# Two-layer cross-attention transformer with mixture-of-experts and gated feed-forward layers

A Trainium2 kernel in raw Bass, and a series of changes to it. Each change is traced through the code, then its result is given.

The kernel runs in phases, and in each phase printed here every engine has its own instruction stream; counting semaphores, raised with `then_inc` and awaited through `after`, order the streams against each other. In the attention and expert phases `pipelined` gives each stage a lag: in step s a stage with lag L handles tile s-L, the stages run in list order, the first and last steps are unrolled, and a `Fori` loop covers the middle. In `layer1_phase` there are 16 tiles of 128 rows; PE transposes and multiplies into PSUM, ACT and DVE copy the results out, GPSIMD and SP handle helper arithmetic and loads and stores. The PSUM tensor `pg` is reused within each step by `transpose_attn`, `transpose_x` and `make_kv`, and `ph` by `project`, `make_q` and `transpose_q`. Many SBUF buffers have two slots indexed by the tile's parity, so a stage also waits until the slot's reader of two tiles ago is done.

## The inputs

The reference program's inputs, by name, type and shape:

~~~text
x: float32 [32, 64, 512]
ctx_4096: float32 [32, 64, 512]
L0_xattn_Wq: float32 [64, 64]
L0_xattn_bq: float32 [64]
L0_xattn_Wk: float32 [64, 64]
L0_xattn_bk: float32 [64]
L0_xattn_Wv: float32 [64, 64]
L0_xattn_bv: float32 [64]
L0_xattn_Wo: float32 [64, 64]
L0_xattn_bo: float32 [64]
L0_ffn_W_gate: float32 [512, 8]
L0_ffn_b_gate: float32 [8]
L0_ffn_W_e: float32 [8, 512, 512]
L0_ffn_b_e: float32 [8, 512]
L1_xattn_Wq: float32 [512, 512]
L1_xattn_Wk: float32 [512, 128]
L1_xattn_Wv: float32 [512, 128]
L1_xattn_Wo: float32 [512, 512]
L1_ffn_w_gate: float32 [1376, 512]
L1_ffn_b_gate: float32 [1376]
L1_ffn_w_up: float32 [1376, 512]
L1_ffn_b_up: float32 [1376]
L1_ffn_w_down: float32 [512, 1376]
L1_ffn_b_down: float32 [512]
~~~

## The kernel

This version passes the check below. Parts that the changes do not touch are left out, as marked.

~~~python
import concourse.bass as bass
from concourse import mybir
from contextlib import ExitStack
F32 = mybir.dt.float32
F32R = mybir.dt.float32r
BF16 = mybir.dt.bfloat16
I32 = mybir.dt.int32
U32 = mybir.dt.uint32
ALU = mybir.AluOpType
ACT = mybir.ActivationFunctionType
AX = mybir.AxisListType
P = 128
BATCH, SEQ, DIM = 32, 64, 512
TILES = BATCH * SEQ // P
KD = DIM // P
EPS = 1e-5
H0 = 8
LH = DIM // H0
SCALE0 = LH ** -0.5
EXPERTS = 8
EW = KD * DIM
REGION = BATCH * SEQ + P
BLOCKS = 2 * TILES + EXPERTS - 1
KVH, GROUP, HD = 8, 4, 16
SCALE1 = HD ** -0.5
INTER = 1376
NI = -(-INTER // P)
TG = 4
def after(eng, *counts, tick):
    for n, (sem, value) in enumerate(counts):
        if not isinstance(value, int):
            eng.wait_ge(sem, value)
            if n == len(counts) - 1 or eng.engine == mybir.EngineType.SP:
                eng.sem_inc(tick, 1)
        elif value > 0:
            eng.wait_ge(sem, value)
def slot_full(t, par):
    return 16 * (t // 2 + 1) if isinstance(t, int) else t * 8 + (16 - 8 * par)
def upto(t, tiles):
    return min(t, tiles) if isinstance(t, int) else t
def pipelined(eng, tiles, stages):
    last_lag = max(lag for _, lag in stages)
    first = last_lag + 2 + last_lag % 2
    until = first + (tiles - first) // 2 * 2
    def peeled(s):
        for stage, lag in stages:
            if 0 <= s - lag < tiles:
                stage(s - lag, (s - lag) % 2)
    for s in range(first):
        peeled(s)
    with eng.Fori(first // 2, until // 2) as i:
        for odd in range(2):
            for stage, lag in stages:
                stage(2 * i + (odd - lag), (odd - lag) % 2)
    for s in range(until, tiles + last_lag):
        peeled(s)
class Ctx:
# ... lines 58 to 60 left out
    def sb(self, name, shape, dt=F32):
        return self.stack.enter_context(self.nc.sbuf_tensor(self.prefix + name, shape, dt))
    def pb(self, name):
        return self.stack.enter_context(self.nc.psum_tensor(self.prefix + name, [P, 512], F32))
    def sem(self, name):
        self.sems.append(self.stack.enter_context(self.nc.semaphore(self.prefix + name)))
# ... lines 67 to 70 left out
            def _(pool):
                numbers = sorted(s.num for s in self.sems)
                first = 0
                for n in range(1, len(numbers) + 1):
                    if n == len(numbers) or numbers[n] != numbers[n - 1] + 1:
                        pool.sem_clear(range(numbers[first], numbers[n - 1] + 1))
                        first = n
def block_diagonal(ap):
    return ap[0:64, 0:64], ap[64:128, 64:128]
def layer0_phase(nc, shared, a):
    with ExitStack() as stack:
# ... lines 82 to 116 left out
        po = stack.enter_context(nc.psum_tensor("a_po", [P, 2, 512], F32))
        N_CONST = 13
# ... lines 119 to 231 left out
        def _(act):
            act.wait_ge(consts_loaded, loaded_consts[0])
            act.wait_ge(made_const, N_CONST)
            def keep_v(t, p):
                after(act, (v_made, t + 1), (o_made, t - 1), tick=act_tick)
                act.activation(v[:, p, :, 0:LH], pv[:, :].rearrange("p (h l) -> p h l", h=H0), ACT.Identity, bias=bv[:, 0:1]).then_inc(v_kept, 1)
            def norm_x(t, p):
                after(act, (rs_ready, t + 1), (q_made, t - 1), tick=act_tick)
                act.activation(xn[:, p, :], x_in[:, p, :], ACT.Identity, scale=rstd[:, p, 0:1], bias=rstd[:, p, 1:2]).then_inc(xn_ready, 1)
            def norm_x1(t, p):
                after(act, (rs2_ready, t + 1), (xt_made, t - 1), (scattered[p], 2 * slot_full(t, p) - 32), tick=act_tick)
                act.activation(xn2[:, p, :], x_res[:, p, :], ACT.Identity, scale=rstd2[:, p, 0:1], bias=rstd2[:, p, 1:2]).then_inc(xn2_ready, 1)
            def exponent(t, p):
                after(act, (s_shifted, t + 1), tick=act_tick)
                act.activation(score[:, p, :], score[:, p, :], ACT.Exp, scale=SCALE0).then_inc(exp_done, 1)
            def keep_probT(t, p):
                after(act, (pt_made, t + 1), (o_made, t - 1), tick=act_tick)
                act.activation(probT[:, p, :], pt[:, :], ACT.Copy).then_inc(pt_kept, 1)
            def keep_xT(t, p):
                after(act, (xt_made, t + 1), (l_made, t - 1), tick=act_tick)
                act.activation(xT[:, p, :], pt[:, :], ACT.Copy).then_inc(xt_kept, 1)
            def high_part(t, p):
                after(act, (w_loaded[p], slot_full(t, p)), tick=act_tick)
                act.activation(shared["w_hi"][:, bass.ds(1024 * t, 1024)], wstage[:, p, :], ACT.Copy).then_inc(w_hi, 1)
            pipelined(act, TILES, [(keep_xT, 4), (keep_probT, 2), (keep_v, 1), (norm_x, 0), (norm_x1, 3), (exponent, 1), (high_part, 1)])
        @block.tensor
        def _(pe):
# ... lines 259 to 265 left out
            def make_v(t, p):
                after(pe, (v_kept, t), tick=pe_tick)
                pe.matmul(pv[:, :], wv[:, :], ctx_in[:, p, :], start=True, stop=True).then_inc(v_made, 1)
            def make_q(t, p):
                after(pe, (xn_ready, t + 1), (k_kept, t + 1), tick=pe_tick)
                for j in range(4):
# ... lines 272 to 281 left out
            def transpose_probs(t, p):
                after(pe, (exp_done, t + 1), (xt_kept, t - 1), tick=pe_tick)
                for j in range(4):
                    mm = pe.transpose(pt[:, P * j:P * j + P], score[:, p, P * j:P * j + P], ident[:, :])
                mm.then_inc(pt_made, 1)
            def make_attn(t, p):
# ... lines 288 to 293 left out
                mm.then_inc(o_made, 1)
            def project(t, p):
                after(pe, (o_kept, t + 1), (x1_ready, t), tick=pe_tick)
                pe.matmul(py[:, :], wo[:, :], attn[:, p, :], start=True, stop=True).then_inc(y_made, 1)
            def transpose_x(t, p):
                after(pe, (xn2_ready, t + 1), (pt_kept, upto(t + 2, TILES)), tick=pe_tick)
                for j in range(4):
                    mm = pe.transpose(pt[:, P * j:P * j + P], xn2[:, p, P * j:P * j + P], ident[:, :])
                mm.then_inc(xt_made, 1)
# ... lines 303 to 315 left out
        def _(dve):
# ... lines 317 to 324 left out
            def by_chunk(ap):
                return ap.rearrange("p (j o) -> p j o", j=4)
# ... lines 327 to 332 left out
            bk4, bq4 = (b[:, :, :].rearrange("p (x a) o -> p x (a o)", x=1).to_broadcast([P, 4, P]) for b in (bk, bq))
            def max_scores(t, p):
                after(dve, (s_made, t + 1), tick=dve_tick)
                dve.tensor_reduce(smax[:, p, :], ps[:, :].rearrange("p (g e) -> p g e", g=8), AX.X, ALU.max).then_inc(max_step, 1)
            def shift_scores(t, p):
                after(dve, (pt_made, t - 1), (max_step, t + 1), tick=dve_tick)
                peak = smax[:, p, :].rearrange("p (g x) -> p g x", x=1).to_broadcast([P, 8, 64])
                dve.tensor_tensor(score[:, p, :].rearrange("p (g e) -> p g e", g=8), ps[:, :].rearrange("p (g e) -> p g e", g=8), peak, ALU.subtract).then_inc(s_shifted, 1)
            def heads():
                return po[:, :, 0:260].rearrange("p b (h l) -> p b h l", h=4)
            def invert_sums(t, p):
                after(dve, (o_made, t + 1), tick=dve_tick)
                dve.reciprocal(rsum[:, p, :, :], heads()[:, :, :, 64:65]).then_inc(sum_step, 1)
            def keep_attn(t, p):
                after(dve, (y_made, t - 1), (sum_step, t + 1), tick=dve_tick)
                dve.tensor_tensor(attn[:, p, :].rearrange("p (b h l) -> p b h l", b=2, h=4), heads()[:, :, :, 0:64],
                                  rsum[:, p, :, :].to_broadcast([P, 2, 4, 64]), ALU.mult).then_inc(o_kept, 1)
# ... lines 350 to 428 left out
def expert_phase(nc, shared, b_e):
    with ExitStack() as stack:
# ... lines 431 to 439 left out
        biased_made, result_made = sem("biased_made"), sem("result_made")
        sp_tick, act_tick, pe_tick, dve_tick = (sem(e + "_tick") for e in ("sp", "act", "pe", "dve"))
        w_hi, w_lo, table = shared["w_hi"], shared["w_lo"], shared["table"]
        y_v = shared["ys"].rearrange("(b p) h -> b p h", p=P)
# ... lines 444 to 446 left out
        def _(sp):
            def load(b, p):
                row = sp.value_load(table[0:1, 0, bass.ds(b, 1)], min_val=0, max_val=EXPERTS * REGION - P)
                after(sp, (t_made, b - 1), tick=sp_tick)
                sp.dma_start(rows[:, p, :], shared["xs"][bass.ds(row, P), :]).then_inc(rows_loaded[p], 16)
                if isinstance(b, int) and b == 1:
                    sp.dma_start(bias[:, :], b_e.rearrange("e h -> (e h)").partition_broadcast(P)).then_inc(bias_loaded, 16)
            def store(b, p):
                after(sp, (result_made, b + 1), tick=sp_tick)
                sp.dma_start(y_v[b, :, :], result[:, p, :]).then_inc(stored[p], 16)
            pipelined(sp, BLOCKS, [(load, 0), (store, 3)])
            for i in range(2):
                sp.wait_ge(stored[i], 16 * ((BLOCKS + 1 - i) // 2))
        @block.gpsimd
        def _(pool):
            identity(pool, ident, zeroed, ident_made)
        @block.tensor
        def _(pe):
            pe.wait_ge(ident_made, 1)
            def transpose_rows(b, p):
                after(pe, (rows_loaded[p], slot_full(b, p)), (lo_kept, b - 1), tick=pe_tick)
                for k in range(KD):
                    mm = pe.transpose(pt[p][:, P * k:P * k + P], rows[:, p, P * k:P * k + P], ident[:, :])
                mm.then_inc(t_made, 1)
            def multiply(b, p):
                at = pe.value_load(table[0:1, 1, bass.ds(b, 1)], min_val=0, max_val=(EXPERTS - 1) * DIM)
                after(pe, (hi_kept, b + 1), (lo_kept, b + 1), (biased_made, b - 1), tick=pe_tick)
                for k in range(KD):
                    hi, lo = rowsT_hi[:, p, P * k:P * k + P], rowsT_lo[:, p, P * k:P * k + P]
                    cols = bass.ds(at * KD + k * DIM, DIM)
                    pe.matmul(py[p][:, :], hi, w_hi[:, cols], start=k == 0, stop=False)
                    pe.matmul(py[p][:, :], hi, w_lo[:, cols], start=False, stop=False)
                    mm = pe.matmul(py[p][:, :], lo, w_hi[:, cols], start=False, stop=k == KD - 1)
                mm.then_inc(y_made, 1)
            pipelined(pe, BLOCKS, [(transpose_rows, 0), (multiply, 1)])
        @block.scalar
        def _(act):
            def keep_high(b, p):
                after(act, (t_made, b + 1), (y_made, b - 1), tick=act_tick)
                act.activation(rowsT_hi[:, p, :], pt[p][:, :], ACT.Copy).then_inc(hi_kept, 1)
            def rectify(b, p):
                after(act, (biased_made, b + 1), (stored[p], slot_full(b, p) - 16), tick=act_tick)
                act.activation(result[:, p, :], biased[:, p, :], ACT.Relu, scale=0.5).then_inc(result_made, 1)
            pipelined(act, BLOCKS, [(keep_high, 0), (rectify, 1)])
        @block.vector
        def _(dve):
            dve.wait_ge(bias_loaded, 16)
            def keep_low(b, p):
                after(dve, (hi_kept, b + 1), (y_made, b - 1), tick=dve_tick)
                dve.tensor_tensor(rowsT_lo[:, p, :], pt[p][:, :], rowsT_hi[:, p, :].bitcast(F32), ALU.subtract).then_inc(lo_kept, 1)
            def add_bias(b, p):
                at = dve.value_load(table[0:1, 1, bass.ds(b, 1)], min_val=0, max_val=(EXPERTS - 1) * DIM)
                after(dve, (y_made, b + 1), (result_made, b - 1), tick=dve_tick)
                dve.tensor_tensor(biased[:, p, :], py[p][:, :], bias[:, bass.ds(at, DIM)], ALU.add).then_inc(biased_made, 1)
            pipelined(dve, BLOCKS, [(keep_low, 0), (add_bias, 1)])
GUC = 2 * KD * INTER // TILES
def layer1_phase(nc, shared, a):
    with ExitStack() as stack:
# ... lines 505 to 520 left out
        names = ("zeroed const_made weights_loaded proj_hi_made proj_lo_made gu_hi gu_lo x2_added x2_ready stat_step mv_ready rs_step "
                 "rs_ready xn_ready xt_made xhi_kept xlo_kept q_made q_kept kv_made kt_kept v_kept keys_ready s_made max_step "
                 "q_rows_kept qt_made s_shifted exp_done pt_made pt_kept o_made sum_step o_kept at_made ahi_kept alo_kept w_made x3_ready yat_ready")
        (zeroed, const_made, weights_loaded, proj_hi_made, proj_lo_made, gu_hi, gu_lo, x2_added, x2_ready, stat_step, mv_ready, rs_step,
         rs_ready, xn_ready, xt_made, xhi_kept, xlo_kept, q_made, q_kept, kv_made, kt_kept, v_kept, keys_ready, s_made, max_step,
         q_rows_kept, qt_made, s_shifted, exp_done, pt_made, pt_kept, o_made, sum_step, o_kept, at_made, ahi_kept, alo_kept, w_made, x3_ready,
         yat_ready) = (sem(n) for n in names.split())
        stat3_step, mv3_ready, rs3_step, rs3_ready, n_ready = (sem(n) for n in ("stat3_step", "mv3_ready", "rs3_step", "rs3_ready", "n_ready"))
        n_stored = [sem(f"n_stored{i}") for i in range(2)]
        proj_loaded = [sem(f"proj_loaded{i}") for i in range(4)]
        x1_loaded, ctx_loaded, y_loaded, gu_loaded, x2_stored, x2_loaded, x3_stored = (
            [sem(f"{n}{i}") for i in range(2)] for n in ("x1_loaded", "ctx_loaded", "y_loaded", "gu_loaded", "x2_stored", "x2_loaded", "x3_stored"))
        sp_tick, act_tick, pool_tick, pe_tick, dve_tick = (sem(e + "_tick") for e in ("sp", "act", "pool", "pe", "dve"))
        N_CONST = 6
        stack.callback(c.clear)
# ... lines 536 to 539 left out
        def _(sp):
# ... lines 541 to 548 left out
            def load_x1(t, p):
                after(sp, (xn_ready, t - 1), (x2_stored[p], slot_full(t, p) - 16), tick=sp_tick)
                sp.dma_start(x_in[:, p, :], shared["x1"][t, :, :]).then_inc(x1_loaded[p], 16)
            def load_ctx(t, p):
# ... lines 553 to 568 left out
            def store_norm(t, p):
                after(sp, (n_ready, t + 1), tick=sp_tick)
                sp.dma_start(shared["n3"][t, :, :], n_out[:, p, :]).then_inc(n_stored[p], 16)
            pipelined(sp, TILES, [(load_ctx, 1), (load_gate_up, 1), (store_x2, 2), (store_x3, 5), (store_norm, 5), (load_x2, 3), (load_x1, 0)])
            for i in range(2):
                sp.wait_ge(n_stored[i], 8 * TILES)
                sp.wait_ge(x3_stored[i], 8 * TILES)
        @block.gpsimd
        def _(pool):
# ... lines 578 to 610 left out
            def scale_x2(t, p):
                after(pool, (mv_ready, t + 1), (xn_ready, t - 1), tick=pool_tick)
                inverse_deviation(t, mv[:, p, :], rstd[:, p, :], rs_step, rs_ready)
            def scale_x3(t, p):
                after(pool, (mv3_ready, t + 1), (n_ready, t - 1), tick=pool_tick)
                inverse_deviation(t, mv3[:, p, :], rstd3[:, p, :], rs3_step, rs3_ready)
            def spread_keys(t, p):
                after(pool, (kt_kept, t + 1), (s_made, 4 * t - 4), tick=pool_tick)
                for b in range(2):
                    pool.tensor_tensor(keys[:, p, b, :].rearrange("p (h e) -> p h e", h=KVH),
                                       kT[:, p, 64 * b:64 * b + 64].rearrange("p (x e) -> p x e", x=1).to_broadcast([P, KVH, 64]),
                                       own_head[:, :].rearrange("p (h x) -> p h x", x=1).to_broadcast([P, KVH, 64]), ALU.mult).then_inc(keys_ready, 1)
            def low_part(t, p):
                after(pool, (gu_hi, t + 1), tick=pool_tick)
                dst = bass.ds(GUC * t, GUC)
                pool.tensor_tensor(shared["gu_lo"][:, dst], stage[:, p, 0:GUC], shared["gu_hi"][:, dst].bitcast(F32), ALU.subtract).then_inc(gu_lo, 1)
            pipelined(pool, TILES, [(add_first, 1), (scale_x2, 1), (scale_x3, 4), (gather, 0), (low_part, 2), (spread_keys, 2)])
        @block.scalar
        def _(act):
            for n in range(4):
                act.wait_ge(proj_loaded[n], 16)
                act.activation(proj_hi[:, n // 2, 1024 * (n % 2):1024 * (n % 2) + 1024], stage[:, n % 2, :], ACT.Copy).then_inc(proj_hi_made, 1)
            def keep_kT(t, p):
                after(act, (kv_made, t + 1), (keys_ready, 2 * t - 2), tick=act_tick)
                act.activation(kT[:, p, :], pg[:, 0:P], ACT.Copy).then_inc(kt_kept, 1)
            def norm_x(t, p):
                after(act, (rs_ready, t + 1), (xt_made, t - 1), tick=act_tick)
                act.activation(xn[:, p, :], x_in[:, p, :], ACT.Identity, scale=rstd[:, p, 0:1], bias=rstd[:, p, 1:2]).then_inc(xn_ready, 1)
            def norm_x3(t, p):
                after(act, (rs3_ready, t + 1), (n_stored[p], slot_full(t, p) - 16), tick=act_tick)
                act.activation(n_out[:, p, :], x_out[:, p, :], ACT.Identity, scale=rstd3[:, p, 0:1], bias=rstd3[:, p, 1:2]).then_inc(n_ready, 1)
            def keep_high_x(t, p):
                after(act, (xt_made, t + 1), (q_made, t - 1), tick=act_tick)
                act.activation(xT_hi[:, p, :], pg[:, :], ACT.Copy).then_inc(xhi_kept, 1)
            def keep_q_rows(t, p):
                after(act, (q_made, t + 1), (qt_made, t - 1), tick=act_tick)
                act.activation(q_rows[:, p, :], ph[:, :], ACT.Copy).then_inc(q_rows_kept, 1)
            def keep_q(t, p):
                after(act, (qt_made, t + 1), (s_made, 4 * t - 4), tick=act_tick)
                act.activation(qT[:, p, :].rearrange("p (b g q) -> p g b q", b=2, g=GROUP),
                               ph[:, :].rearrange("p (g b q) -> p g b q", g=GROUP, b=2), ACT.Copy).then_inc(q_kept, 1)
            def exponent(i):
                def stage_(t, p):
                    after(act, (s_shifted, 4 * t + i + 1), tick=act_tick)
                    act.activation(score[:, i % 2, :], score[:, i % 2, :], ACT.Exp, scale=SCALE1).then_inc(exp_done, 1)
                return stage_
            def keep_probT(i):
                def stage_(t, p):
                    after(act, (pt_made, 4 * t + i + 1), (o_made, 4 * t + i - 1), tick=act_tick)
                    act.activation(probT[:, i % 2, :], pt[i % 2][:, :], ACT.Copy).then_inc(pt_kept, 1)
                return stage_
            def keep_high_attn(t, p):
                after(act, (at_made, t + 1), (w_made, t - 1), tick=act_tick)
                act.activation(aT_hi[:, p, :].rearrange("p (g b q) -> p b g q", g=GROUP, b=2),
                               pg[:, :].rearrange("p (b g q) -> p b g q", b=2, g=GROUP), ACT.Copy).then_inc(ahi_kept, 1)
            def high_part(t, p):
                after(act, (gu_loaded[p], slot_full(t, p)), tick=act_tick)
                act.activation(shared["gu_hi"][:, bass.ds(GUC * t, GUC)], stage[:, p, 0:GUC], ACT.Copy).then_inc(gu_hi, 1)
            pipelined(act, TILES, [(keep_high_attn, 4), (exponent(0), 3), (exponent(1), 3), (keep_high_x, 2), (keep_probT(0), 3),
                                   (exponent(2), 3), (keep_probT(1), 3), (exponent(3), 3), (keep_kT, 2), (keep_probT(2), 3), (norm_x3, 4),
                                   (keep_probT(3), 3), (norm_x, 1), (keep_q_rows, 2), (high_part, 1), (keep_q, 2)])
        @block.tensor
        def _(pe):
            pe.wait_ge(const_made, N_CONST)
            pe.wait_ge(weights_loaded, 32)
            pe.wait_ge(proj_lo_made, 4)
            def transpose_x(t, p):
                after(pe, (ahi_kept, t - 1), (alo_kept, t - 1), (kt_kept, t), (v_kept, 4 * t), (xn_ready, t + 1), tick=pe_tick)
                for k in range(KD):
                    mm = pe.transpose(pg[:, P * k:P * k + P], xn[:, p, P * k:P * k + P], ident[:, :])
                mm.then_inc(xt_made, 1)
            def make_q(t, p):
                after(pe, (xhi_kept, t + 1), (xlo_kept, t + 1), (x3_ready, t - 1), tick=pe_tick)
                for k in range(KD):
                    hi, lo = xT_hi[:, p, P * k:P * k + P], xT_lo[:, p, P * k:P * k + P]
                    cols = slice(DIM * k, DIM * k + DIM)
                    pe.matmul(ph[:, :], hi, proj_hi[:, 0, cols], start=k == 0, stop=False)
                    pe.matmul(ph[:, :], hi, proj_lo[:, 0, cols], start=False, stop=False)
                    mm = pe.matmul(ph[:, :], lo, proj_hi[:, 0, cols], start=False, stop=k == KD - 1)
                mm.then_inc(q_made, 1)
            def transpose_q(t, p):
                after(pe, (q_rows_kept, t + 1), tick=pe_tick)
                for g in range(GROUP):
                    mm = pe.transpose(ph[:, P * g:P * g + P], q_rows[:, p, P * g:P * g + P], ident[:, :])
                mm.then_inc(qt_made, 1)
            def make_kv(t, p):
                after(pe, (ctx_loaded[p], slot_full(t, p)), (xhi_kept, t + 1), (xlo_kept, t + 1), tick=pe_tick)
                rows = ctxT[:, p, :].rearrange("p (k n) -> p k n", k=KD)
                for k in range(KD):
                    pe.matmul(pg[:, 0:P], wk[:, k, :], rows[:, k, :], start=k == 0, stop=k == KD - 1)
                for k in range(KD):
                    mm = pe.matmul(pg[:, P:2 * P], rows[:, k, :], wv[:, k, :], start=k == 0, stop=k == KD - 1)
                mm.then_inc(kv_made, 1)
            def scores(i):
                def stage_(t, p):
                    after(pe, (q_kept, t + 1), (keys_ready, 2 * t + 2), (s_shifted, 4 * t + i - 1), tick=pe_tick)
                    pe.matmul(ps[i % 2][:, :], qT[:, p, P * i:P * i + P], keys[:, p, i // 2, :], start=True, stop=True).then_inc(s_made, 1)
                return stage_
            def transpose_probs(i):
                def stage_(t, p):
                    after(pe, (exp_done, 4 * t + i + 1), (pt_kept, 4 * t + i - 1), tick=pe_tick)
                    for j in range(4):
                        mm = pe.transpose(pt[i % 2][:, P * j:P * j + P], score[:, i % 2, P * j:P * j + P], ident[:, :])
                    mm.then_inc(pt_made, 1)
                return stage_
            def attend(i):
                def stage_(t, p):
                    b = i // 2
                    after(pe, (pt_kept, 4 * t + i + 1), (o_kept, 2 * t + b - 1), tick=pe_tick)
                    for j in range(4):
                        at = 136 * (i % 2) + 34 * j
                        mm = pe.matmul(po[b][:, at:at + 34], probT[:, i % 2, P * j:P * j + P],
                                       values[:, p, b, j, :, :].rearrange("p r d -> p (r d)"), start=True, stop=True)
                    mm.then_inc(o_made, 1)
                return stage_
            def transpose_attn(t, p):
                after(pe, (o_kept, 2 * t + 2), (kt_kept, upto(t + 2, TILES)), (v_kept, 4 * upto(t + 2, TILES)), tick=pe_tick)
                for i in range(4):
                    mm = pe.transpose(pg[:, P * i:P * i + P], attn[:, p, P * i:P * i + P], ident[:, :])
                mm.then_inc(at_made, 1)
            def project(t, p):
                after(pe, (ahi_kept, t + 1), (alo_kept, t + 1), (q_kept, upto(t + 2, TILES)), tick=pe_tick)
                for g in range(GROUP):
                    hi, lo = aT_hi[:, p, P * g:P * g + P], aT_lo[:, p, P * g:P * g + P]
                    cols = slice(DIM * g, DIM * g + DIM)
                    pe.matmul(ph[:, :], hi, proj_hi[:, 1, cols], start=g == 0, stop=False)
                    pe.matmul(ph[:, :], hi, proj_lo[:, 1, cols], start=False, stop=False)
                    mm = pe.matmul(ph[:, :], lo, proj_hi[:, 1, cols], start=False, stop=g == GROUP - 1)
                mm.then_inc(w_made, 1)
            pipelined(pe, TILES, [(scores(0), 3), (transpose_attn, 4), (scores(1), 3), (project, 4), (transpose_x, 2), (transpose_probs(0), 3),
                                  (scores(2), 3), (transpose_probs(1), 3), (scores(3), 3), (attend(0), 3), (make_kv, 2), (transpose_probs(2), 3),
                                  (attend(1), 3), (transpose_probs(3), 3), (make_q, 2), (attend(2), 3), (transpose_q, 2), (attend(3), 3)])
        @block.vector
        def _(dve):
            dve.wait_ge(const_made, N_CONST)
            for n in range(4):
                dve.wait_ge(proj_hi_made, n + 1)
                cols = slice(1024 * (n % 2), 1024 * (n % 2) + 1024)
                dve.tensor_tensor(proj_lo[:, n // 2, cols], stage[:, n % 2, :], proj_hi[:, n // 2, cols].bitcast(F32), ALU.subtract).then_inc(proj_lo_made, 1)
            def add_second(t, p):
                after(dve, (x2_added, t + 1), tick=dve_tick)
                dve.tensor_tensor(x_in[:, p, :], x_in[:, p, :], y_in[:, p, 1, :], ALU.add).then_inc(x2_ready, 1)
            def sum_x2(t, p):
                after(dve, (x2_ready, t + 1), tick=dve_tick)
                dve.bn_stats(stats[:, p, :], x_in[:, p, :]).then_inc(stat_step, 1)
            def average_x2(t, p):
                after(dve, (stat_step, t + 1), (rs_ready, t - 1), tick=dve_tick)
                dve.bn_aggr(mv[:, p, :], stats[:, p, :]).then_inc(mv_ready, 1)
            def keep_low_x(t, p):
                after(dve, (xhi_kept, t + 1), (q_made, t - 1), tick=dve_tick)
                dve.tensor_tensor(xT_lo[:, p, :], pg[:, :], xT_hi[:, p, :].bitcast(F32), ALU.subtract).then_inc(xlo_kept, 1)
            def keep_values(t, p):
                after(dve, (kt_kept, t + 1), (o_made, 4 * t - 4), tick=dve_tick)
                for r in range(2):
                    for b in range(2):
                        made = pg[64 * b:64 * b + 64, P:2 * P].rearrange("p (j r d) -> p j r d", j=4, r=2)
                        dve.tensor_copy(values[64 * r:64 * r + 64, p, b, :, r, 0:HD], made[:, :, r, :]).then_inc(v_kept, 1)
            def score_rows(i):
                return ps[i % 2][:, :].rearrange("p (h e) -> p h e", h=KVH)
            def max_scores(i):
                def stage_(t, p):
                    after(dve, (s_made, 4 * t + i + 1), tick=dve_tick)
                    dve.tensor_reduce(smax[:, i % 2, :], score_rows(i), AX.X, ALU.max).then_inc(max_step, 1)
                return stage_
            def shift_scores(i):
                def stage_(t, p):
                    after(dve, (max_step, 4 * t + i + 1), (pt_made, 4 * t + i - 1), tick=dve_tick)
                    peak = smax[:, i % 2, :].rearrange("p (h x) -> p h x", x=1).to_broadcast([P, KVH, 64])
                    dve.tensor_tensor(score[:, i % 2, :].rearrange("p (h e) -> p h e", h=KVH), score_rows(i), peak, ALU.subtract).then_inc(s_shifted, 1)
                return stage_
            def heads(b):
                return po[b][:, 0:272].rearrange("p (c h d) -> p c h d", c=2, h=KVH)
            def invert_sums(b):
                def stage_(t, p):
                    after(dve, (o_made, 4 * t + 2 * b + 2), tick=dve_tick)
                    dve.reciprocal(rsum[:, b, :, :, :], heads(b)[:, :, :, HD:HD + 1]).then_inc(sum_step, 1)
                return stage_
            def keep_attn(b):
                def stage_(t, p):
                    after(dve, (sum_step, 2 * t + b + 1), (at_made, t - 1), tick=dve_tick)
                    dve.tensor_tensor(attn[:, p, 256 * b:256 * b + 256].rearrange("p (c h d) -> p c h d", c=2, h=KVH), heads(b)[:, :, :, 0:HD],
                                      rsum[:, b, :, :, :].to_broadcast([P, 2, KVH, HD]), ALU.mult).then_inc(o_kept, 1)
                return stage_
            def keep_low_attn(t, p):
                after(dve, (ahi_kept, t + 1), (w_made, t - 1), tick=dve_tick)
                order = "p (g b q) -> p b g q"
                dve.tensor_tensor(aT_lo[:, p, :].rearrange(order, g=GROUP, b=2), pg[:, :].rearrange("p (b g q) -> p b g q", b=2, g=GROUP),
                                  aT_hi[:, p, :].bitcast(F32).rearrange(order, g=GROUP, b=2), ALU.subtract).then_inc(alo_kept, 1)
            def add_attn(t, p):
                after(dve, (w_made, t + 1), (x2_loaded[p], slot_full(t, p)), tick=dve_tick)
                dve.tensor_tensor(x_out[:, p, :], ph[:, :], x_out[:, p, :], ALU.add).then_inc(x3_ready, 1)
            def sum_x3(t, p):
                after(dve, (x3_ready, t + 1), tick=dve_tick)
                dve.bn_stats(stats3[:, p, :], x_out[:, p, :]).then_inc(stat3_step, 1)
            def average_x3(t, p):
                after(dve, (stat3_step, t + 1), (rs3_ready, t - 1), tick=dve_tick)
                dve.bn_aggr(mv3[:, p, :], stats3[:, p, :]).then_inc(mv3_ready, 1)
            pipelined(dve, TILES, [(max_scores(0), 3), (keep_low_attn, 4), (shift_scores(0), 3), (max_scores(1), 3), (add_second, 1),
                                   (shift_scores(1), 3), (sum_x2, 1), (add_attn, 4), (average_x2, 1), (keep_low_x, 2), (max_scores(2), 3),
                                   (sum_x3, 4), (shift_scores(2), 3), (average_x3, 4), (max_scores(3), 3), (shift_scores(3), 3), (keep_values, 2),
                                   (invert_sums(0), 3), (keep_attn(0), 3), (invert_sums(1), 3), (keep_attn(1), 3)])
def ffn_phase(nc, shared, a, out):
    TOK, GROUPS, LAST = TG * P, TILES // TG, NI - 1
    with ExitStack() as stack:
        c = Ctx(nc, stack, "d_")
        sb, pb, sem = c.sb, c.pb, c.sem
        down_hi, down_lo = sb("down_hi", [P, NI, DIM], F32R), sb("down_lo", [P, NI, DIM], F32R)
        ident = sb("ident", [P, P])
        b_gate, b_up, minus_gate, b_down = sb("b_gate", [P, NI]), sb("b_up", [P, NI]), sb("minus_gate", [P, NI]), sb("b_down", [P, DIM])
        stage, n_in, x_res = sb("stage", [P, 2, DIM]), sb("n_in", [P, TG, DIM]), sb("x_res", [P, TG, DIM])
        nT_hi, nT_lo = sb("nT_hi", [P, KD, TOK], F32R), sb("nT_lo", [P, KD, TOK], F32R)
        expo, hid = sb("expo", [P, 2, TOK]), sb("hid", [P, 2, TOK])
        hid_hi, hid_lo = sb("hid_hi", [P, 2, TOK], F32R), sb("hid_lo", [P, 2, TOK], F32R)
        pgate, pup = [pb(f"pgate{i}") for i in range(2)], [pb(f"pup{i}") for i in range(2)]
        pdown = [pb(f"pdown{i}") for i in range(TG)]
        tbank = (pgate[1], pup[1])
        names = ("zeroed ident_made bias_loaded minus_made down_hi_made down_lo_made t_made nhi_kept nlo_kept gate_made up_made "
                 "expo_made expo_step gated hid_made hi_made lo_made down_done res_biased y_ready")
        (zeroed, ident_made, bias_loaded, minus_made, down_hi_made, down_lo_made, t_made, nhi_kept, nlo_kept, gate_made, up_made,
         expo_made, expo_step, gated, hid_made, hi_made, lo_made, down_done, res_biased, y_ready) = (sem(n) for n in names.split())
        n_loaded, res_loaded, stored = ([sem(f"{n}{i}") for i in range(TG)] for n in ("n_loaded", "res_loaded", "stored"))
        down_loaded = [sem(f"down_loaded{i}") for i in range(2)]
        sp_tick, act_tick, pool_tick, pe_tick, dve_tick = (sem(e + "_tick") for e in ("sp", "act", "pool", "pe", "dve"))
        stack.callback(c.clear)
        block = stack.enter_context(nc.Block())
        out_v = out.rearrange("(t b) s d -> t (b s) d", b=2)
        gu_hi, gu_lo = shared["gu_hi"], shared["gu_lo"]
        def width(i):
            return min(P, INTER - P * i)
        def read_before(g, i):
            return NI * g + i - (1 if i else 0)
        @block.sync
        def _(sp):
            def load(g):
                for n in range(TG):
                    after(sp, (t_made, TG * (g - 1) + n + 1), tick=sp_tick)
                    sp.dma_start(n_in[:, n, :], shared["n3"][TG * g + n, :, :]).then_inc(n_loaded[n], 16)
            def load_residual(g):
                for n in range(TG):
                    after(sp, (stored[n], 16 * g), tick=sp_tick)
                    sp.dma_start(x_res[:, n, :], shared["x3"][TG * g + n, :, :]).then_inc(res_loaded[n], 16)
            load(0)
            for buf, b in ((b_gate, "b_gate"), (b_up, "b_up")):
                sp.dma_start(buf[:, 0:LAST], a[b + "_main"]).then_inc(bias_loaded, 16)
                sp.dma_start(buf[0:width(LAST), LAST:NI], a[b + "_rest"]).then_inc(bias_loaded, 16)
            sp.dma_start(b_down[:, :], a["b_down"].partition_broadcast(P)).then_inc(bias_loaded, 16)
            for i in range(NI):
                if i >= 2:
                    sp.wait_ge(down_lo_made, i - 1)
                sp.dma_start(stage[0:width(i), i % 2, :], a["w_down"][P * i:P * i + width(i), :]).then_inc(down_loaded[i % 2], 16)
            load_residual(0)
            with sp.Fori(1, GROUPS) as g:
                load(g)
                load_residual(g)
        @block.gpsimd
        def _(pool):
            identity(pool, ident, zeroed, ident_made)
            pool.wait_ge(bias_loaded, 80)
            pool.tensor_scalar(minus_gate[:, 0:LAST], b_gate[:, 0:LAST], -1.0, None, ALU.mult).then_inc(minus_made, 1)
            pool.wait_ge(minus_made, 1)
            pool.tensor_scalar(minus_gate[0:width(LAST), LAST:NI], b_gate[0:width(LAST), LAST:NI], -1.0, None, ALU.mult).then_inc(minus_made, 1)
            for i in range(NI):
                pool.wait_ge(down_hi_made, i + 1)
                w = width(i)
                pool.tensor_tensor(down_lo[0:w, i, :], stage[0:w, i % 2, :], down_hi[0:w, i, :].bitcast(F32), ALU.subtract).then_inc(down_lo_made, 1)
            def group(g):
                for n in range(TG):
                    after(pool, (res_loaded[n], 16 * g + 16), tick=pool_tick)
                    pool.tensor_tensor(x_res[:, n, :], x_res[:, n, :], b_down[:, :], ALU.add).then_inc(res_biased, 1)
                for n in range(TG):
                    after(pool, (y_ready, TG * g + n + 1), tick=pool_tick)
                    pool.dma_start(out_v[TG * g + n, :, :], x_res[:, n, :]).then_inc(stored[n], 16)
            pool.wait_ge(minus_made, 2)
            with pool.Fori(0, GROUPS) as g:
                group(g)
            for n in range(TG):
                pool.wait_ge(stored[n], 16 * GROUPS)
        @block.scalar
        def _(act):
            act.wait_ge(minus_made, 2)
            def keep_high_n(g, n):
                after(act, (t_made, TG * g + n + 1), tick=act_tick)
                act.activation(nT_hi[:, :, P * n:P * n + P], tbank[n % 2][:, :].rearrange("p (k n) -> p k n", k=KD), ACT.Copy).then_inc(nhi_kept, 1)
            def exponent(g, i):
                w = width(i)
                after(act, (gate_made, NI * g + i + 1), (gated, read_before(g, i)), tick=act_tick)
                act.activation(expo[0:w, i % 2, :], pgate[i % 2][0:w, :], ACT.Exp, scale=-1.0, bias=minus_gate[0:w, i:i + 1]).then_inc(expo_made, 1)
            def keep_high(g, i):
                w = width(i)
                after(act, (hid_made, NI * g + i + 1), (down_done, read_before(g, i)), tick=act_tick)
                act.activation(hid_hi[0:w, i % 2, :], hid[0:w, i % 2, :], ACT.Copy).then_inc(hi_made, 1)
            def group(g):
                keep_high_n(g, 0)
                keep_high_n(g, 1)
                if not isinstance(g, int):
                    keep_high(g - 1, LAST)
                keep_high_n(g, 2)
                keep_high_n(g, 3)
                for i in range(NI):
                    if isinstance(g, int):
                        w = width(i)
                        act.wait_ge(down_loaded[i % 2], 16 * (i // 2 + 1))
                        act.activation(down_hi[0:w, i, :], stage[0:w, i % 2, :], ACT.Copy).then_inc(down_hi_made, 1)
                    exponent(g, i)
                    if i:
                        keep_high(g, i - 1)
            group(0)
            with act.Fori(1, GROUPS) as g:
                group(g)
            keep_high(GROUPS - 1, LAST)
        @block.tensor
        def _(pe):
            pe.wait_ge(ident_made, 1)
            def transpose_n(g, n):
                free = (nlo_kept, TG * g + n - 1) if n >= 2 else ((gated, hid_made)[n], NI * g - 1)
                after(pe, (n_loaded[n], 16 * g + 16), free, tick=pe_tick)
                for k in range(KD):
                    mm = pe.transpose(tbank[n % 2][:, P * k:P * k + P], n_in[:, n, P * k:P * k + P], ident[:, :])
                mm.then_inc(t_made, 1)
            def product(g, i, which, bank, read, made):
                w = width(i)
                after(pe, (read, read_before(g, i)), tick=pe_tick)
                for k in range(KD):
                    cols = slice((which * KD + k) * INTER + P * i, (which * KD + k) * INTER + P * i + w)
# ... lines 935 to 938 left out
            def down(g, i):
                w = width(i)
                after(pe, (hi_made, NI * g + i + 1), (lo_made, NI * g + i + 1), tick=pe_tick)
                if isinstance(g, int) and g == 0:
                    pe.wait_ge(down_lo_made, i + 1)
                for n in range(TG):
                    if i == 0:
                        after(pe, (y_ready, TG * (g - 1) + n + 1), tick=pe_tick)
                    hi, lo = hid_hi[0:w, i % 2, P * n:P * n + P], hid_lo[0:w, i % 2, P * n:P * n + P]
                    pe.matmul(pdown[n][:, :], hi, down_hi[0:w, i, :], start=i == 0, stop=False)
# ... lines 949 to 951 left out
            def group(g):
                for n in range(TG):
                    transpose_n(g, n)
                if not isinstance(g, int):
                    down(g - 1, LAST)
                after(pe, (nlo_kept, TG * g + TG), tick=pe_tick)
                for i in range(NI):
                    product(g, i, 0, pgate[i % 2], gated, gate_made)
# ... lines 960 to 1012 left out
def build(nc, a, out, phases=4):
    with ExitStack() as stack:
        def sb(name, shape, dt=F32):
            return stack.enter_context(nc.sbuf_tensor(name, shape, dt))
        def dram(name, shape):
            return nc.dram_tensor(name, shape, F32, kind="Internal").ap()
# ... lines 1019 to 1025 left out
        with ExitStack() as moe:
            shared["w_hi"] = moe.enter_context(nc.sbuf_tensor("expert_w_hi", [P, EXPERTS * EW], F32R))
            shared["w_lo"] = moe.enter_context(nc.sbuf_tensor("expert_w_lo", [P, EXPERTS * EW], F32R))
# ... lines 1029 to 1045 left out
TRANSPOSED = ("L0_xattn_Wq", "L0_xattn_Wk", "L0_xattn_Wv", "L0_xattn_Wo", "L1_ffn_w_gate", "L1_ffn_w_up", "L1_ffn_w_down")
# ... lines 1047 to 1060 left out
def kernel(**inputs):
# ... lines 1062 to 1066 left out
    args = {n: nc.dram_tensor(n, x.shape, mybir.dt.from_np(x.dtype), kind="ExternalInput").ap() for n, x in arrays.items()}
    out = nc.dram_tensor("out", (BATCH, SEQ, DIM), F32, kind="ExternalOutput").ap()
# ... lines 1069 to 1072 left out
~~~

## The check

Each version is built for the chip and then run in the instruction-level simulator with its race detector on. The run must end, and the outputs must be finite and agree with the reference within bounds. A version can fail by a data race (a PSUM bank conflict among them), a semaphore race, a deadlock, NaN or inf, wrong values, a read of memory that it has not written, or a refusal by the build. The simulator fills memory that was never written with NaN and refuses most reads of bytes that still belong to an earlier tile.

## Change 1, to the kernel above

~~~diff
--- before.py
+++ after.py
@@ -666,8 +666,8 @@
             def high_part(t, p):
                 after(act, (gu_loaded[p], slot_full(t, p)), tick=act_tick)
                 act.activation(shared["gu_hi"][:, bass.ds(GUC * t, GUC)], stage[:, p, 0:GUC], ACT.Copy).then_inc(gu_hi, 1)
-            pipelined(act, TILES, [(keep_high_attn, 4), (exponent(0), 3), (exponent(1), 3), (keep_high_x, 2), (keep_probT(0), 3),
-                                   (exponent(2), 3), (keep_probT(1), 3), (exponent(3), 3), (keep_kT, 2), (keep_probT(2), 3), (norm_x3, 4),
+            pipelined(act, TILES, [(keep_high_attn, 4), (exponent(0), 3), (exponent(1), 3), (keep_probT(0), 3), (exponent(2), 3),
+                                   (keep_probT(1), 3), (keep_high_x, 2), (exponent(3), 3), (keep_probT(2), 3), (keep_kT, 2), (norm_x3, 4),
                                    (keep_probT(3), 3), (norm_x, 1), (keep_q_rows, 2), (high_part, 1), (keep_q, 2)])
         @block.tensor
         def _(pe):
@@ -675,7 +675,7 @@
             pe.wait_ge(weights_loaded, 32)
             pe.wait_ge(proj_lo_made, 4)
             def transpose_x(t, p):
-                after(pe, (ahi_kept, t - 1), (alo_kept, t - 1), (kt_kept, t), (v_kept, 4 * t), (xn_ready, t + 1), tick=pe_tick)
+                after(pe, (xn_ready, t + 1), (ahi_kept, t - 1), (alo_kept, t - 1), tick=pe_tick)
                 for k in range(KD):
                     mm = pe.transpose(pg[:, P * k:P * k + P], xn[:, p, P * k:P * k + P], ident[:, :])
                 mm.then_inc(xt_made, 1)
@@ -737,9 +737,10 @@
                     pe.matmul(ph[:, :], hi, proj_lo[:, 1, cols], start=False, stop=False)
                     mm = pe.matmul(ph[:, :], lo, proj_hi[:, 1, cols], start=False, stop=g == GROUP - 1)
                 mm.then_inc(w_made, 1)
-            pipelined(pe, TILES, [(scores(0), 3), (transpose_attn, 4), (scores(1), 3), (project, 4), (transpose_x, 2), (transpose_probs(0), 3),
-                                  (scores(2), 3), (transpose_probs(1), 3), (scores(3), 3), (attend(0), 3), (make_kv, 2), (transpose_probs(2), 3),
-                                  (attend(1), 3), (transpose_probs(3), 3), (make_q, 2), (attend(2), 3), (transpose_q, 2), (attend(3), 3)])
+            pipelined(pe, TILES, [(transpose_attn, 4), (scores(0), 3), (scores(1), 3), (project, 4), (transpose_probs(0), 3), (scores(2), 3),
+                                  (transpose_probs(1), 3), (transpose_x, 2), (scores(3), 3), (attend(0), 3), (transpose_probs(2), 3),
+                                  (make_kv, 2), (attend(1), 3), (transpose_probs(3), 3), (make_q, 2), (attend(2), 3), (attend(3), 3),
+                                  (transpose_q, 2)])
         @block.vector
         def _(dve):
             dve.wait_ge(const_made, N_CONST)
@@ -806,9 +807,9 @@
                 after(dve, (stat3_step, t + 1), (rs3_ready, t - 1), tick=dve_tick)
                 dve.bn_aggr(mv3[:, p, :], stats3[:, p, :]).then_inc(mv3_ready, 1)
             pipelined(dve, TILES, [(max_scores(0), 3), (keep_low_attn, 4), (shift_scores(0), 3), (max_scores(1), 3), (add_second, 1),
-                                   (shift_scores(1), 3), (sum_x2, 1), (add_attn, 4), (average_x2, 1), (keep_low_x, 2), (max_scores(2), 3),
-                                   (sum_x3, 4), (shift_scores(2), 3), (average_x3, 4), (max_scores(3), 3), (shift_scores(3), 3), (keep_values, 2),
-                                   (invert_sums(0), 3), (keep_attn(0), 3), (invert_sums(1), 3), (keep_attn(1), 3)])
+                                   (shift_scores(1), 3), (sum_x2, 1), (add_attn, 4), (average_x2, 1), (max_scores(2), 3), (sum_x3, 4),
+                                   (shift_scores(2), 3), (average_x3, 4), (keep_low_x, 2), (max_scores(3), 3), (keep_values, 2),
+                                   (shift_scores(3), 3), (invert_sums(0), 3), (keep_attn(0), 3), (invert_sums(1), 3), (keep_attn(1), 3)])
 def ffn_phase(nc, shared, a, out):
     TOK, GROUPS, LAST = TG * P, TILES // TG, NI - 1
     with ExitStack() as stack:
~~~

This change reorders the stages of the ACT, PE and DVE pipelines in `layer1_phase` and drops the `kt_kept` and `v_kept` waits from `transpose_x`. Two things are to be checked: whether the remaining waits order every `transpose_x` write of `pg` after the `keep_kT` and `keep_values` reads, and whether `keep_values`, `shift_scores(3)`, `exponent(3)` and `keep_kT` wait on one another without a cycle.

Step s of `pipelined` runs `transpose_x` on tile s-2 and `transpose_attn` on tile s-4. `transpose_attn` now leads the PE list and waits `(kt_kept, upto(t + 2, TILES)), (v_kept, 4 * upto(t + 2, TILES))`, which is s-2 and 4(s-2): all reads of `pg` through tile s-3. Step 3 has no `transpose_attn`. There `transpose_probs(0)` precedes `transpose_x` and needs `exp_done` 1, hence `shift_scores(0)`, which DVE runs after step 2's `keep_values`; the Trainium skill's PSUM page calls that queue strict FIFO. `keep_values` itself waits on `kt_kept`, so the first place holds.

In step 3 the softmax stages handle tile 0, and `keep_kT` and `keep_values` tile 1. DVE reaches `keep_values` with `kt_kept` at 1 and needs 2. The second count is `keep_kT`, which on ACT stands behind `exponent(3)`. `exponent(3)` needs `s_shifted` 4; `shift_scores(0)` to `shift_scores(2)` gave 3. The fourth is `shift_scores(3)`, which on DVE stands behind `keep_values`. The circle closes, and both engines stop.

Verdict: it deadlocks.

Result: the version deadlocked.

~~~text
DeadlockException: Deadlock detected!
simulate(): machine quiescent with 12 timeline(s) still parked — deadlock:
  Core 0: DVE waits for ACT, ACT waits for DVE.
  The program has branches, so an instruction said to be still to come may never run.
  Core 0: DVE is stuck at I-5658 (TensorCopy, kernel.py:768): c_kt_kept (Sem199) is 1 and must be >= 2. ACT I-4106 (Activation, kernel.py:635) would add 1, but comes 3 instructions after I-4101, where ACT is stuck; 6 more instructions would add to it.
  Core 0: ACT is stuck at I-4101 (Activation, kernel.py:655): c_s_shifted (Sem206) is 3 and must be >= 4. DVE I-5664 (TensorTensor, kernel.py:780) would add 1, but comes 5 instructions after I-5658, where DVE is stuck; 28 more instructions would add to it.
[cut]
~~~

## Change 2, to the kernel above

~~~diff
--- before.py
+++ after.py
@@ -737,7 +737,7 @@
                     pe.matmul(ph[:, :], hi, proj_lo[:, 1, cols], start=False, stop=False)
                     mm = pe.matmul(ph[:, :], lo, proj_hi[:, 1, cols], start=False, stop=g == GROUP - 1)
                 mm.then_inc(w_made, 1)
-            pipelined(pe, TILES, [(scores(0), 3), (transpose_attn, 4), (scores(1), 3), (project, 4), (transpose_x, 2), (transpose_probs(0), 3),
+            pipelined(pe, TILES, [(scores(0), 3), (transpose_attn, 4), (scores(1), 3), (transpose_x, 2), (project, 4), (transpose_probs(0), 3),
                                   (scores(2), 3), (transpose_probs(1), 3), (scores(3), 3), (attend(0), 3), (make_kv, 2), (transpose_probs(2), 3),
                                   (attend(1), 3), (transpose_probs(3), 3), (make_q, 2), (attend(2), 3), (transpose_q, 2), (attend(3), 3)])
         @block.vector
@@ -806,7 +806,7 @@
                 after(dve, (stat3_step, t + 1), (rs3_ready, t - 1), tick=dve_tick)
                 dve.bn_aggr(mv3[:, p, :], stats3[:, p, :]).then_inc(mv3_ready, 1)
             pipelined(dve, TILES, [(max_scores(0), 3), (keep_low_attn, 4), (shift_scores(0), 3), (max_scores(1), 3), (add_second, 1),
-                                   (shift_scores(1), 3), (sum_x2, 1), (add_attn, 4), (average_x2, 1), (keep_low_x, 2), (max_scores(2), 3),
+                                   (shift_scores(1), 3), (keep_low_x, 2), (sum_x2, 1), (add_attn, 4), (average_x2, 1), (max_scores(2), 3),
                                    (sum_x3, 4), (shift_scores(2), 3), (average_x3, 4), (max_scores(3), 3), (shift_scores(3), 3), (keep_values, 2),
                                    (invert_sums(0), 3), (keep_attn(0), 3), (invert_sums(1), 3), (keep_attn(1), 3)])
 def ffn_phase(nc, shared, a, out):
~~~

This change moves `transpose_x` ahead of `project` in the PE stage list and `keep_low_x` ahead of `sum_x2`, `add_attn` and `average_x2` in the DVE list. Two things are to be checked: whether `transpose_x` overwrites `pg` only after `keep_high_attn` and `keep_low_attn` have read it, and whether `keep_low_x` in its new place can get `xhi_kept` without needing a later DVE stage.

In step s, `transpose_attn` writes `pg` for tile s-4, and `keep_high_attn` and `keep_low_attn` read it, raising `ahi_kept` and `alo_kept` to s-3. `transpose_x` runs tile t = s-2, and its own waits `(ahi_kept, t - 1), (alo_kept, t - 1)` ask for exactly s-3. It therefore does not need `project` in front of it. Its `(kt_kept, t), (v_kept, 4 * t)` cover the previous tile's `keep_kT` and four `keep_values` copies, also in step 3, where no `transpose_attn` runs.

`keep_low_x` of tile s-2 needs `xhi_kept` s-1 from `keep_high_x`. On ACT only `keep_high_attn`, `exponent(0)` and `exponent(1)` stand before that stage. The exponents need `s_shifted` 4(s-3)+1 and 4(s-3)+2, from `shift_scores(0)` and `shift_scores(1)`, both still ahead of `keep_low_x` on DVE. `keep_high_x` also needs `transpose_x`, whose `alo_kept` count comes from `keep_low_attn`, second on DVE. PE's `scores(0)` and `scores(1)` before it need `s_shifted` counts of the previous step only. Every prerequisite lies earlier, and no later DVE stage is needed.

Verdict: it passes the check.

Result: the version passed the check.

## Change 3, on top of change 2

~~~diff
--- before.py
+++ after.py
@@ -666,8 +666,8 @@
             def high_part(t, p):
                 after(act, (gu_loaded[p], slot_full(t, p)), tick=act_tick)
                 act.activation(shared["gu_hi"][:, bass.ds(GUC * t, GUC)], stage[:, p, 0:GUC], ACT.Copy).then_inc(gu_hi, 1)
-            pipelined(act, TILES, [(keep_high_attn, 4), (exponent(0), 3), (exponent(1), 3), (keep_high_x, 2), (keep_probT(0), 3),
-                                   (exponent(2), 3), (keep_probT(1), 3), (exponent(3), 3), (keep_kT, 2), (keep_probT(2), 3), (norm_x3, 4),
+            pipelined(act, TILES, [(keep_high_attn, 4), (exponent(0), 3), (exponent(1), 3), (keep_probT(0), 3), (exponent(2), 3),
+                                   (keep_probT(1), 3), (keep_high_x, 2), (exponent(3), 3), (keep_probT(2), 3), (keep_kT, 2), (norm_x3, 4),
                                    (keep_probT(3), 3), (norm_x, 1), (keep_q_rows, 2), (high_part, 1), (keep_q, 2)])
         @block.tensor
         def _(pe):
~~~

This change moves `keep_high_x` behind `keep_probT(0)`, `exponent(2)` and `keep_probT(1)`, and `keep_kT` behind `keep_probT(2)`, in the ACT stage list. Two things are to be checked: whether `exponent(2)` can get its `s_shifted` count while `keep_low_x` precedes `shift_scores(2)` and waits on `xhi_kept`, and whether `make_kv` overwrites `pg` only after `keep_high_x` and `keep_low_x` have read it.

The first step in which both stage groups run is step 3: the softmax stages, lag 3, take tile 0, while `keep_high_x` and `keep_low_x`, lag 2, take tile 1. Step 2 left `xhi_kept` at 1. On DVE, `shift_scores(0)` and `shift_scores(1)` raise `s_shifted` to 2, and then `keep_low_x` waits `(xhi_kept, t + 1)`, which is 2.

That second count comes from `keep_high_x` of tile 1. ACT now issues `exponent(2)` and `keep_probT(1)` before it. `exponent(2)` waits `(s_shifted, 4 * t + i + 1)`, which is 3. The third count comes from `shift_scores(2)`, and DVE has `keep_low_x` ahead of it. PE can complete `scores(2)`, which needs `s_shifted` only at 1, but `max_scores(2)` is also behind `keep_low_x`. ACT stands at 2 of 3, DVE at 1 of 2, and each owes the other the missing increment.

`make_kv` waits `(xhi_kept, t + 1), (xlo_kept, t + 1)` before writing `pg`. Both reads of its tile are counted there, so that overwrite is ordered. The circle at the first place stops the run.

Verdict: it deadlocks.

Result: the version deadlocked.

~~~text
DeadlockException: Deadlock detected!
simulate(): machine quiescent with 11 timeline(s) still parked — deadlock:
  Core 0: DVE waits for ACT, ACT waits for DVE.
  The program has branches, so an instruction said to be still to come may never run.
  Core 0: DVE is stuck at I-5658 (TensorTensor, kernel.py:761): c_xhi_kept (Sem194) is 1 and must be >= 2. ACT I-4099 (Activation, kernel.py:644) would add 1, but comes 2 instructions after I-4095, where ACT is stuck; 6 more instructions would add to it.
  Core 0: ACT is stuck at I-4095 (Activation, kernel.py:655): c_s_shifted (Sem206) is 2 and must be >= 3. DVE I-5668 (TensorTensor, kernel.py:779) would add 1, but comes 6 instructions after I-5658, where DVE is stuck; 29 more instructions would add to it.
[cut]
~~~

## Change 4, to the kernel above

~~~diff
--- before.py
+++ after.py
@@ -666,8 +666,8 @@
             def high_part(t, p):
                 after(act, (gu_loaded[p], slot_full(t, p)), tick=act_tick)
                 act.activation(shared["gu_hi"][:, bass.ds(GUC * t, GUC)], stage[:, p, 0:GUC], ACT.Copy).then_inc(gu_hi, 1)
-            pipelined(act, TILES, [(keep_high_attn, 4), (exponent(0), 3), (exponent(1), 3), (keep_high_x, 2), (keep_probT(0), 3),
-                                   (exponent(2), 3), (keep_probT(1), 3), (exponent(3), 3), (keep_kT, 2), (keep_probT(2), 3), (norm_x3, 4),
+            pipelined(act, TILES, [(keep_high_attn, 4), (exponent(0), 3), (exponent(1), 3), (keep_probT(0), 3), (exponent(2), 3),
+                                   (keep_probT(1), 3), (keep_high_x, 2), (exponent(3), 3), (keep_probT(2), 3), (keep_kT, 2), (norm_x3, 4),
                                    (keep_probT(3), 3), (norm_x, 1), (keep_q_rows, 2), (high_part, 1), (keep_q, 2)])
         @block.tensor
         def _(pe):
~~~

This change reorders only the ACT stage list, so that `keep_high_x` follows `keep_probT(1)` and `keep_kT` follows `keep_probT(2)`. Two things are to be checked: whether `keep_kT` still reads `pg` before `transpose_attn` or `transpose_x` writes it again, and whether the ACT order of `exponent(2)` and `keep_high_x` agrees with the DVE order of `keep_low_x` and `shift_scores(2)`.

`keep_kT` of tile t reads `pg[:, 0:P]` and raises `kt_kept` to t+1. The next writers run one step later. `transpose_attn`, then on tile t-1, waits `(kt_kept, upto(t + 2, TILES))`, which is t+1; `transpose_x`, then on tile t+1, waits `(kt_kept, t)` with its own t, again t+1. Moving `keep_kT` later on ACT makes PE wait longer but leaves its read before either write.

DVE keeps the order `keep_low_x`, `max_scores(2)`, `sum_x3`, `shift_scores(2)`, while ACT now has `exponent(2)`, `keep_probT(1)`, `keep_high_x`. In step 3 the exponents take tile 0 and the `x` stages tile 1. `shift_scores(0)` and `shift_scores(1)` bring `s_shifted` to 2; `exponent(2)` needs 3, which only `shift_scores(2)` adds.

DVE cannot pass `keep_low_x` to reach it: that stage needs `xhi_kept` 2, and step 2 left 1. The missing count is `keep_high_x` of tile 1, queued on ACT behind `exponent(2)`. ACT waits for DVE and DVE for ACT, so neither advances.

Verdict: it deadlocks.

Result: the version deadlocked.

~~~text
DeadlockException: Deadlock detected!
simulate(): machine quiescent with 13 timeline(s) still parked — deadlock:
  Core 0: ACT waits for DVE, DVE waits for ACT.
  The program has branches, so an instruction said to be still to come may never run.
  Core 0: ACT is stuck at I-4095 (Activation, kernel.py:655): c_s_shifted (Sem206) is 2 and must be >= 3. DVE I-5668 (TensorTensor, kernel.py:779) would add 1, but comes 3 instructions after I-5663, where DVE is stuck; 29 more instructions would add to it.
  Core 0: DVE is stuck at I-5663 (TensorTensor, kernel.py:761): c_xhi_kept (Sem194) is 1 and must be >= 2. ACT I-4099 (Activation, kernel.py:644) would add 1, but comes 2 instructions after I-4095, w
~~~

## Change 5, on top of change 2

~~~diff
--- before.py
+++ after.py
@@ -675,7 +675,7 @@
             pe.wait_ge(weights_loaded, 32)
             pe.wait_ge(proj_lo_made, 4)
             def transpose_x(t, p):
-                after(pe, (ahi_kept, t - 1), (alo_kept, t - 1), (kt_kept, t), (v_kept, 4 * t), (xn_ready, t + 1), tick=pe_tick)
+                after(pe, (xn_ready, t + 1), (ahi_kept, t - 1), (alo_kept, t - 1), tick=pe_tick)
                 for k in range(KD):
                     mm = pe.transpose(pg[:, P * k:P * k + P], xn[:, p, P * k:P * k + P], ident[:, :])
                 mm.then_inc(xt_made, 1)
~~~

This change removes the `kt_kept` and `v_kept` waits from `transpose_x` and puts its `xn_ready` wait first. Two things are to be checked: whether other PE waits order each `transpose_x` after `keep_values` of the tile before has read `pg`, including peeled steps without `transpose_attn`, and whether the reordered wait list still increments `pe_tick` as the loop's semaphore accounting needs.

From step 4 on, `transpose_attn` precedes `transpose_x` on PE and waits for `kt_kept` s-2 and `v_kept` 4(s-2), covering the tile before. Step 3 runs `transpose_x` on tile 1 with no `transpose_attn`. Only `scores(0)` and `scores(1)` of tile 0 stand before it in that step: they wait for `q_kept` 1 and `keys_ready` 2, and their `s_shifted` values -1 and 0 produce no wait. `keys_ready` follows `keep_kT`, not `keep_values`.

The remaining waits of `transpose_x` are `xn_ready` 2 and two zero counts. `xn_ready` goes back through `norm_x` and `scale_x2` to `average_x2` of tile 1, which in DVE's step 2 stands ahead of `keep_values` of tile 0. Nothing asks for `v_kept` 4. PE may write all of `pg`, columns `P:2 * P` included, while `keep_values` reads them: one bank, the same quadrants, which the Trainium skill's PSUM page describes as a collision on the chip.

In the loop every count is an expression, so the last entry still adds one `pe_tick` per call; the accounting is unchanged. The unordered read is a data race.

Verdict: it fails with a data race.

Result: the version failed with a data race.

~~~text
PsumBankConflict: PSUM bank conflict (core 0): PE WRITE(c_pg) and the earlier DVE READ(c_pg) both use PSUM bank 6, partitions 0-31, and nothing orders them: the earlier instruction is DVE instruction #468 and engine PE is only synchronized with DVE instructions through #465. Two engines may not access one 2048-byte PSUM bank within the same 32-partition quadrant at the same time, reads included and whether or not their bytes overlap (here partitions 0-63 on DVE and 0-127 on PE): the bank is one single-ported RAM per partition and the hardware does not arbitrate. On trn2 the NEFF runs to completion and NRT reports TRAINIUM_NC_ERROR_TYPE_PSUM_COLLISION (NRT_EXEC_COMPLETED_WITH_ERR, code 1004), a colliding read can return corrupted data and a colliding Activation or DVE write is mostly dropped; measured for every pairing of a PE write, an Activation read or write and a DVE read or write in one block, clean across quadrants and across banks. Order the two with a semaphore wait, or put them on different banks. (neuron-cc's scheduler fences such pairs, in a pass concourse does not run; Tile serializes the accesses to each PSUM bank.)
[cut]
~~~
